# A change to a kernel

A Trainium2 kernel in raw Bass for eight cores. Each change is traced through the code before it is run; then its result is given, and at the end why.

## The inputs

From the reference program:

~~~python
kernel_name = 'mk_conv_attn_hybrid_d4_conv_nchw256_r2_7b7df3'
~~~

The reference program's inputs, by name, type and shape, before any split over the cores:

~~~text
x: float32 [4, 128, 32, 32]
L0_conv_w_qkv: float32 [384, 128]
L0_conv_b_qkv: float32 [384]
L1_conv_theta_w: float32 [64, 128]
L1_conv_theta_b: float32 [64]
L1_conv_phi_w: float32 [64, 128]
L1_conv_phi_b: float32 [64]
L1_conv_g_w: float32 [64, 128]
L1_conv_g_b: float32 [64]
L1_conv_W_w: float32 [128, 64]
L1_conv_W_b: float32 [128]
L1_conv_bn_gamma: float32 [128]
L1_conv_bn_beta: float32 [128]
L2_attn_w_qkv: float32 [128, 3072]
L2_attn_w_proj: float32 [1024, 128]
L2_attn_b_proj: float32 [128]
L2_ffn_router_w: float32 [8, 128]
L2_ffn_w1: float32 [8, 128, 128]
L2_ffn_b1: float32 [8, 128]
L2_ffn_w2: float32 [8, 128, 128]
L2_ffn_b2: float32 [8, 128]
L3_attn_W_in: float32 [584, 128]
L3_attn_conv_w: float32 [320, 4]
L3_attn_conv_b: float32 [320]
L3_attn_dt_bias: float32 [8]
L3_attn_A_log: float32 [8]
L3_attn_Dp: float32 [8]
L3_attn_gnorm_w: float32 [256]
L3_attn_norm_w: float32 [128]
L3_attn_W_out: float32 [128, 256]
L3_ffn_Wg: float32 [128, 8]
L3_ffn_bg: float32 [8]
L3_ffn_W1: float32 [8, 128, 512]
L3_ffn_b1: float32 [8, 512]
L3_ffn_W2: float32 [8, 512, 128]
L3_ffn_b2: float32 [8, 128]
~~~

## The kernel

This version passes the check below. Parts that the changes do not touch are left out, as marked.

~~~python
from contextlib import ExitStack
import concourse.bass as bass
from concourse import mybir
ALU = mybir.AluOpType
ACT = mybir.ActivationFunctionType
AX = mybir.AxisListType
F32 = mybir.dt.float32
BF16 = mybir.dt.bfloat16
F32R = mybir.dt.float32r
ds = bass.ds
CORES = 8
P = 128
B, C, HH, WW = 4, 128, 32, 32
N = HH * WW
# ... lines 15 to 28 left out
CI = 64
# ... lines 30 to 32 left out
HALF = N // 2
CL = N // P
OWN0 = CL // 2
BOTH = [slice(0, HALF), slice(HALF, N)]
OWN = [slice(HALF, N)]
E = 8
TOPK = 2
PARTS = 3
DI, DS, NH = 256, 32, 8
HD = DI // NH
CD = DI + 2 * DS
TAPS = 4
RMS_EPS = 1.1920929e-07
def wait(eng, sem, value):
    if value > 0:
        eng.wait_ge(sem, value)
class Chain:
    def __init__(self, eng, sem):
        self.eng, self.sem, self.base, self.n = eng, sem, 0, 0
    def at(self, base):
# ... lines 53 to 57 left out
def build(nc, A, out):
    ctx = ExitStack()
    with ctx:
        def sem(name):
            return ctx.enter_context(nc.semaphore(name))
        def sb(name, shape, dt=F32, where=ctx):
            return where.enter_context(nc.sbuf_tensor(name, shape, dt))
        def sb_top(name, shape, dt=F32, where=ctx):
            return where.enter_context(nc.sbuf_tensor(name, shape, dt, side="right"))
        ps = ctx.enter_context(nc.psum_tensor("ps", [P, 8, 512], F32))
        side = sb("side", [P, 2])
        ident = sb("ident", [P, P])
        identb = sb("identb", [P, P], BF16)
        eps5 = sb("eps5", [P, 1])
# ... lines 72 to 74 left out
        ones = sb("ones", [P, P])
# ... lines 76 to 84 left out
        sz = sb("sz", [P, 2, HALF], where=in_two_parts)
# ... lines 86 to 88 left out
        XN = sb("XN", [P, N])
# ... lines 90 to 94 left out
        XO = sb("XO", [P, N])
# ... lines 96 to 171 left out
        PROB_AT = [sum((i + 5) * P for i in range(s)) for s in range(5)]
        prob2 = sb_top("prob2", [P, PROB_AT[4]], where=sD)
        def prob_keys(s, first, n):
            at = PROB_AT[s % 4] + first * P
# ... lines 176 to 249 left out
        dpar = sb_top("dpar", [P, NH])
        gnw = sb_top("gnw", [P, 2])
        nw = sb_top("nw", [P, 1])
        upto = sb_top("upto", [P, P])
        after = sb_top("after", [P, P])
# ... lines 255 to 260 left out
        wzh = sb_top("wzh", [P, DI], F32R)
        wzl = sb_top("wzl", [P, DI], F32R)
        woutg = sb_top("woutg", [P, 2, P])
        moe2 = Moe("moe2", 4, OWN, [moe1])
        sE = ExitStack()
        xrh = sb("xrh", [P, 2, TAPS - 1 + HALF], F32R, where=sE)
        xrl = sb("xrl", [P, 2, TAPS - 1 + HALF], F32R, where=sE)
        small = {n: sb("ss_" + n, [P, CL, NH], where=sE) for n in
                 ("dtr", "mag", "u", "den", "s", "s2", "poly", "pos", "dt", "a", "wst")}
        ea = sb("ea", [P, NH], where=sE)
        sums = sb("sums", [P, 2, OWN0 + CL // 2, NH], where=sE)
# ... lines 272 to 288 stand in the diff
        gy, gsq, osb = dev, sq, XN[:, 0:HALF]
        sE.close()
        d_x = [sem("d_x0"), sem("d_x1")]
        d_const = sem("d_const")
        d_weights = [sem(f"d_weights{group}") for group in range(6)]
        d_out = sem("d_out")
        stage_end = sem("stage_end")
        dve_chain = sem("dve_chain")
        casts_ready, fill_done = sem("casts_ready"), sem("fill_done")
        block = ctx.enter_context(nc.Block())
        gst_ready, gst_mm, gstd_ready, xpad_ready, pj0_mm, pj0_out = (sem(n) for n in (
            "gst_ready", "gst_mm", "gstd_ready", "xpad_ready", "pj0_mm", "pj0_out"))
        qm_ready, s0_ready, sub_done, exp_done, rsum0_ready, norm0_done, upd_ready = (sem(n) for n in (
            "qm_ready", "s0_ready", "sub_done", "exp_done", "rsum0_ready", "norm0_done", "upd_ready"))
        pt_mm, pt_out, v0_mm, v0_out, pv0_done, od_out, x0_done = (sem(n) for n in (
            "pt_mm", "pt_out", "v0_mm", "v0_out", "pv0_done", "od_out", "x0_done"))
        th_mm, th_out, pg_mm, pg_out, pg_ready, gT_mm, gT_out = (sem(n) for n in (
            "th_mm", "th_out", "pg_mm", "pg_out", "pg_ready", "gT_mm", "gT_out"))
        f_mm, f_max, f_exp, rsum1_ready, p1_norm, t1_mm = (sem(n) for n in (
            "f_mm", "f_max", "f_exp", "rsum1_ready", "p1_norm", "t1_mm"))
        d_phi = [sem(f"d_phi{b}") for b in range(B)]
        p1_out = [sem("p1_out0"), sem("p1_out1")]
        wy_mm, wy_out, bstd_ready, bn_ready, bn_out = (sem(n) for n in (
            "wy_mm", "wy_out", "bstd_ready", "bn_ready", "bn_out"))
        mean_mm, sq_done, var_mm, std_done, xn_done, xh_done = (sem(n) for n in (
            "mean_mm", "sq_done", "var_mm", "std_done", "xn_done", "xh_done"))
        centre_ready = sem("centre_ready")
        rstd_ready, rb_mm, rms_std, rms_ready, rms_mm = (sem(n) for n in (
            "rstd_ready", "rb_mm", "rms_std", "rms_ready", "rms_mm"))
        w3_mm, pc_mm, pc_out, pc_low = (sem(n) for n in ("w3_mm", "pc_mm", "pc_out", "pc_low"))
        sc_mm, mx_done, ex_done, rc_done, nm_done = (sem(n) for n in ("sc_mm", "mx_done", "ex_done", "rc_done", "nm_done"))
        t_mm = [sem("t_mm0"), sem("t_mm1")]
        t_out = [sem("t_out0"), sem("t_out1")]
        t_low = [sem("t_low0"), sem("t_low1")]
        pv_mm, xo_done = sem("pv_mm"), sem("xo_done")
        w3h_ready, w3l_ready = sem("w3h_ready"), sem("w3l_ready")
        lg_mm, lsub_ready, ex_ready, wp_ready, wT_mm, wT_out = (sem(n) for n in (
            "lg_mm", "lsub_ready", "ex_ready", "wp_ready", "wT_mm", "wT_out"))
        xl_done, hw_out, hh_out, pool_chain = (sem(n) for n in ("xl_done", "hw_out", "hh_out", "pool_chain"))
        up_mm, g_out, h_out, cb_mm, cb_out, dn_mm, yw_out, xa_done, xa_start, wh_out, wl_out, b2_ready = (sem(n) for n in (
            "up_mm", "g_out", "h_out", "cb_mm", "cb_out", "dn_mm", "yw_out", "xa_done", "xa_start", "wh_out",
            "wl_out", "b2_ready"))
        xr_ready, xrh_done, xrl_done, lead_ready, wk_ready, wkh_ready, wkl_ready, cb_ready, d_cb = (sem(n) for n in (
# ... lines 332 to 343 stand in the diff
            eng.drain().then_inc(stage_end, 1)
            if meanwhile:
                meanwhile()
            eng.wait_ge(stage_end, ENGINES * (k + 1))
        W_CONST = [(ident, "ident"), (side, "side")]
        W_STAGE1 = [(w0, "w0"), (b0, "b0"), (group4, "group4"), (hmask, "hmask"),
                    (parity, "parity")]
        W_STAGE2 = [(thw, "thw"), (pgw, "pgw"), (ww[CI:2 * CI, :], "ww"), (thb, "thb"), (pgb, "pgb"), (wb, "wb"), (bng, "bng"), (self_, "sel"), (tie, "tie")]
# ... lines 352 to 369 left out
        def turns(s):
            t = tile_of(s)[2]
            return [(s % 2, 0, t + 1)] if t < 4 else [(0, 0, 4), (1, 4, t - 3)]
# ... lines 373 to 384 left out
        MADE = FIRST_MADE + [piece for s in range(TILES) for piece in made_at(s)]
# ... lines 386 to 404 left out
        def _(sp):
# ... lines 406 to 408 left out
            sp.dma_start(X[:, 0:N], A["x"][0]).then_inc(d_x[0], 16)
# ... lines 410 to 413 left out
            for b in range(1, B):
                sp.dma_start(X[:, b * N:(b + 1) * N], A["x"][b]).then_inc(d_x[1], 16)
# ... lines 416 to 436 left out
        def _(pe):
            def stage1():
# ... lines 439 to 447 left out
                def project(b, n):
                    bank = 6 + n % 2
                    kind, piece = PIECE_ORDER[n][0], int(PIECE_ORDER[n][1])
                    wait(pe, w3l_ready, 2 * (b - 1))
                    wait(pe, xpad_ready, 2 * b + (1 if kind == "q" else 2))
                    wait(pe, pj0_out, PIECES * b + n - 1)
                    if kind == "k":
                        mm = pe.matmul(ps[:, bank, 0:SIDE * WIN], w0[:, P:2 * P],
                                       xband[:, b % 2, 2 * piece, :, :].rearrange("p x y -> p (x y)"), start=True, stop=True)
                        if piece == KPIECES - 1:
                            mm = pe.matmul(ps[:, bank, SIDE * WIN:SIDE * (WIN + BS)].rearrange("p (x y) -> p x y", y=BS),
                                           w0[:, P:2 * P], xband[:, b % 2, NB - 1, :, BS:WIN], start=True, stop=True)
                    else:
                        for m in range(4):
                            mm = pe.matmul(ps[:, bank, m * P:(m + 1) * P].rearrange("p (x y) -> p x y", y=BS), w0[:, 0:P],
                                           xband[:, b % 2, 4 * piece + m, 2:2 + WW, 2:2 + BS], start=True, stop=True)
                    mm.then_inc(pj0_mm, 1)
# ... lines 465 to 534 left out
            def idle(n, bank):
                for m in range(n):
                    pe.matmul(ps[:, bank, :].rearrange("p (m q) -> p m q", q=P), identb[:], identb[:].unsqueeze(1).broadcast_to([P, 4, P]),
                              start=True, stop=True)
            def stage2(k):
# ... lines 540 to 546 left out
                def project(s):
                    wait(pe, pg_out, s - 3)
                    pe.matmul(ps[:, 2 + s % 4, :], pgw[:], X[:, s * TT:(s + 1) * TT], start=True, stop=True).then_inc(pg_mm, 1)
# ... lines 550 to 556 left out
                def scores(u):
# ... lines 558 to 561 left out
                    for i in range(2):
                        for hf, keys in enumerate((pg, phi_low)):
                            rows = slice(hf * CI, (hf + 1) * CI)
# ... lines 565 to 604 left out
            def norm(c, k, src, cols, rms=False, moe=None):
# ... lines 606 to 621 left out
                def spread(dst, inverses, i):
                    for m in range(tiles):
                        mm = pe.matmul(ps[:, dst, m * P:(m + 1) * P], inverses[:, i, m:m + 1].broadcast_to([P, P]), ident[:],
                                       start=True, stop=True)
                    return mm
# ... lines 627 to 636 left out
                if moe:
                    for i, x in enumerate(cols):
                        pe.wait_ge(xn_done, NORM_OUT[c] + i + 1)
                        for m in range(tiles):
                            at = i * tiles + m
# ... lines 642 to 647 left out
            def stage3(k):
                pe.wait_ge(w3l_ready, 4)
                pe.wait_ge(casts_ready, 3)
                def make(n):
                    kind, what, bank = MADE[n]
# ... lines 653 to 655 left out
                    if kind == "q":
                        hf, g = divmod(what, H2)
                        part, x, at = g // 4, BOTH[hf], slice(g % 4 * P, (g % 4 + 1) * P)
# ... lines 659 to 728 left out
            def experts1(m, k):
# ... lines 730 to 738 left out
                def spread(u):
                    t, e = divmod(u, E)
                    wait(pe, hw_out, u - 1)
                    if u < 2:
                        pe.wait_ge(wT_out, u + 1)
                    pe.matmul(ps[:, 6 + u % 2, :], sel[:, e, :], m.wT[:, t * TT:(t + 1) * TT], start=True, stop=True).then_inc(cb_mm, 1)
# ... lines 745 to 774 left out
            def experts2(m, k):
# ... lines 776 to 785 left out
                def spread(e):
                    wait(pe, cb_out, e - 1)
                    pe.matmul(ps[:, 6 + e % 2, :], sel[:, e, :], m.wT[:], start=True, stop=True).then_inc(cb_mm, 1)
# ... lines 789 to 813 left out
            def stage5(k):
# ... lines 815 to 820 left out
                def conv(i):
                    c, m = divmod(i, OWN0)
                    width = DI + DS if c == 0 else CD
                    if i == 0:
                        pe.wait_ge(xrl_done, 1)
                        pe.wait_ge(lead_ready, 1)
                        pe.wait_ge(wkl_ready, 1)
                        pe.wait_ge(d_cb, 16 * PARTS)
                    if i == OWN0:
                        pe.wait_ge(xrh_done, 3)
                        pe.wait_ge(xrl_done, 3)
                    wait(pe, silu_ready, i - 1)
                    dst = ps[:, 1 + i % 2, 0:width]
                    pe.matmul(dst, ones3[:], cbr[:, 0:width], start=True, stop=False)
                    for tap in range(TAPS):
                        x = slice(m * P + tap, (m + 1) * P + tap)
                        mm = in_parts(pe, dst, xrh[:, c, x], xrl[:, c, x], wkh[:, tap, 0:width], wkl[:, tap, 0:width],
                                      start=False, stop=(tap == TAPS - 1))
                    mm.then_inc(cv_mm, 1)
                def decays():
                    pe.wait_ge(a_ready, 1)
                    a = small["a"]
                    pe.matmul(ps[:, 0, 0:OWN0 * NH], upto[:], a[:, OWN0:CL, :].rearrange("p c h -> p (c h)"), start=True, stop=True)
                    pe.matmul(ps[:, 0, OWN0 * NH:2 * OWN0 * NH], ones[:], a[:, OWN0:CL, :].rearrange("p c h -> p (c h)"),
                              start=True, stop=True)
                    to_end = ps[:, 0, CL * NH:2 * CL * NH]
                    pe.matmul(to_end, after[:], a[:].rearrange("p c h -> p (c h)"), start=True, stop=False)
                    for n in range(1, OWN0):
                        mm = pe.matmul(to_end[:, 0:(OWN0 - n) * NH], ones[:], a[:, n:OWN0, :].rearrange("p c h -> p (c h)"),
                                       start=False, stop=(n == OWN0 - 1))
# ... lines 851 to 870 stand in the diff
                                h = 4 * r + q
# ... lines 872 to 974 stand in the diff
            norm(0, 2, XO, BOTH)
            stage3(3)
            norm(1, None, XO, BOTH, moe=moe1)
            experts1(moe1, 4)
            norm(2, None, XO, BOTH, rms=True)
            stage5(5)
            norm(3, None, XO, OWN, moe=moe2)
            experts2(moe2, 6)
        @block.vector
        def _(dve):
            link = Chain(dve, dve_chain)
            def stage1():
# ... lines 987 to 995 left out
                def group_vars(k, images):
# ... lines 997 to 1000 left out
                    dve.tensor_tensor(gvar[:, images], gdev[:, images], gmv[:, images, 1], ALU.add).then_inc(gst_ready, 1)
# ... lines 1002 to 1027 left out
                def invert(n):
# ... lines 1029 to 1031 left out
                    dve.reciprocal(sum0[:, n % 2, :], sum0[:, n % 2, :]).then_inc(rsum0_ready, 1)
# ... lines 1033 to 1060 left out
            def stage2(k):
# ... lines 1062 to 1108 left out
                for i in range(NB):
                    dve.wait_ge(bn_out, i * P // TT + 1)
                    x = slice(i * P, (i + 1) * P)
                    hf, part, at = i // 4, i // 2 % 2, slice(i % 2 * P, (i % 2 + 1) * P)
# ... lines 1113 to 1157 left out
            def stage3(k):
                wait_loaded(dve, 2)
                def low_piece(n):
                    kind, what, bank = MADE[n]
# ... lines 1162 to 1212 left out
            def router(m, group):
# ... lines 1214 to 1233 left out
                inverse = m.top[:].unsqueeze(2).broadcast_to([P, cl, E])
# ... lines 1235 to 1269 left out
            def experts2(m, k):
# ... lines 1271 to 1275 left out
                def weigh(e):
# ... lines 1277 to 1279 left out
                    dve.scalar_tensor_tensor(m.yw[:, e % 2, :], ps[:, 4 + e % 2, :], m.b2[:, e:e + 1], m.cb[:, e % 2, :],
                                             ALU.add, ALU.mult).then_inc(yw_out, 1)
# ... lines 1282 to 1290 left out
                dve.tensor_tensor(x, x, m.yw[:, (E - 1) % 2, :], ALU.add).then_inc(xa_done, 1)
                end_stage(dve, k)
            def conv_weights():
                wait_loaded(dve, MAMBA)
                dve.tensor_tensor(wk[:], cwb[:], wx[:].unsqueeze(1).broadcast_to([P, TAPS, CD]), ALU.mult).then_inc(wk_ready, 1)
# ... lines 1296 to 1300 left out
            def low_weights2(first, last):
                m = moe2
                for n in range(first, last):
                    e, j = divmod(n, 2)
                    l, w, h = ((m.w1l, m.w1, m.w1h), (m.w2l, m.w2, m.w2h))[j]
                    dve.wait_ge(wh_out, m.w0 + n + 1)
                    low(dve, l[:, e, :], w[:, e, :], h[:, e, :]).then_inc(wl_out, 1)
            def stage5(k):
# ... lines 1309 to 1315 left out
                link(dve.tensor_scalar(v["den"], v["u"], 2.0, None, ALU.add))
                link(dve.reciprocal(v["den"], v["den"]))
                link(dve.tensor_tensor(v["s"], v["u"], v["den"], ALU.mult))
                link(dve.tensor_tensor(v["s2"], v["s"], v["s"], ALU.mult))
                terms = 9
                link(dve.tensor_scalar(v["poly"], v["s2"], 1.0 / (2 * terms + 1), None, ALU.mult))
                for n in range(terms - 1, 0, -1):
                    link(dve.scalar_tensor_tensor(v["poly"], v["poly"], 1.0 / (2 * n + 1), v["s2"], ALU.add, ALU.mult))
                link(dve.scalar_tensor_tensor(v["poly"], v["poly"], 1.0, v["s"], ALU.add, ALU.mult))
# ... lines 1325 to 1390 stand in the diff
            norm(0, 2, XO, BOTH, XN)
            stage3(3)
            norm(1, None, XO, BOTH, XN, moe=moe1)
            experts1(moe1, 4)
            norm(2, None, XO, BOTH, xr, rms=True)
            stage5(5)
            norm(3, None, XO, OWN, XN, moe=moe2)
            experts2(moe2, 6)
        @block.scalar
        def _(act):
            def stage1():
# ... lines 1402 to 1408 left out
                def copy_piece(b, n):
                    bank = 6 + n % 2
# ... lines 1411 to 1425 left out
                def copy_probT(n):
                    wait(act, pt_mm, n + 1)
                    wait(act, pv0_done, n - 1)
                    act.activation(probT[:, n % 2, :, :].rearrange("p m q -> p (m q)"), ps[:, 2, :], ACT.Copy).then_inc(pt_out, 1)
                def exps(n):
                    wait(act, sub_done, n + 1)
                    pr = prob[:, n % 4, :, :].rearrange("p j k -> p (j k)")
                    act.activation(pr, pr, ACT.Exp).then_inc(exp_done, 1)
                def copy_values(n):
                    wait(act, v0_mm, n + 1)
                    wait(act, pv0_done, n - 1)
                    act.activation(vw[:, n % 2, :, :].rearrange("p m c -> p (m c)"), ps[:, 3, :], ACT.Copy).then_inc(v0_out, 1)
# ... lines 1438 to 1448 left out
                act.activation(identb[:], ident[:], ACT.Copy).then_inc(casts_ready, 1)
                act.activation(wmask[:], wmaskf[:], ACT.Copy).then_inc(casts_ready, 1)
                for m in range(4):
                    copy_piece(0, m)
                for n in range(GROUPS + LAG0 + 1):
# ... lines 1454 to 1465 left out
                    if n in FOLD_AT:
                        for j in range(2):
                            k = 2 * FOLD_AT.index(n) + j
                            act.wait_ge(w3_mm, k + 1)
                            act.activation(w3h[:, k, :], ps[:, 6 + j, :], ACT.Copy).then_inc(w3h_ready, 1)
# ... lines 1471 to 1474 left out
            def early_sqrt():
                act.activation(warm[:, 0:1], eps5[:], ACT.Sqrt)
            def stage2(k):
# ... lines 1478 to 1485 left out
                def exps(s):
                    act.wait_ge(f_max, s + 1)
                    wait(act, t1_mm, 2 * (s - 1))
                    wait(act, p1_norm, s - 1)
                    for t in range(4):
                        act.activation(prob1[:, s % 2, t, :], ps[:, 2 * (s % 2) + t // 2, t % 2 * MK:(t % 2 + 1) * MK], ACT.Exp,
                                       bias=negmax1[:, s % 2, t:t + 1], accum_out=sum1[:, s % 2, t:t + 1]).then_inc(f_exp, 1)
# ... lines 1493 to 1559 left out
            def high_weights2(first, last):
                m = moe2
                if first == 0:
                    wait_loaded(act, MOE2)
                for n in range(first, last):
                    e, j = divmod(n, 2)
                    w, h = ((m.w1, m.w1h), (m.w2, m.w2h))[j]
                    act.activation(h[:, e, :], w[:, e, :], ACT.Copy).then_inc(wh_out, 1)
# ... lines 1568 to 1573 left out
            def stage3(k):
                def copy_piece(n):
                    kind, what, bank = MADE[n]
# ... lines 1577 to 1584 left out
                def exps(s):
                    hf, g, t = tile_of(s)
                    wait(act, mx_done, s + 1)
                    if s >= 4:
                        for bank, first, n in turns(s - 4):
                            wait(act, t_mm[bank], turned(bank, s - 4))
                    banks = ps[:, s % 4:s % 4 + 1, :] if hf == 0 else ps[:, 2 * (s % 2):2 * (s % 2) + 2, :]
                    act.activation(prob_keys(s, 0, t + 1), banks.rearrange("p b k -> p (b k)")[:, 0:(t + 1) * P], ACT.Exp,
                                   bias=nmax2[:, s % 8:s % 8 + 1], accum_out=sum2[:, s % 4:s % 4 + 1]).then_inc(ex_done, 1)
                def copy_probT(s):
                    u, q = s // 4, slice(s % 4 * P, (s % 4 + 1) * P)
                    wait(act, pv_mm, u - 1)
                    for bank, first, n in turns(s):
                        wait(act, t_mm[bank], turned(bank, s))
                        turn = ps[:, 4 + bank, 0:n * P].rearrange("p (m q) -> p m q", q=P)
                        act.activation(pTh[:, u % 2, first:first + n, q], turn, ACT.Copy).then_inc(t_out[bank], 1)
# ... lines 1601 to 1613 left out
            def router(m):
                act.wait_ge(lsub_ready, m.n0 + 1)
                act.activation(m.ex[:], m.w[:], ACT.Exp).then_inc(ex_ready, 1)
# ... lines 1617 to 1620 left out
            def experts1(m, k):
                router(m)
                def gelu(u):
# ... lines 1624 to 1626 left out
                    act.activation(m.h[:, u % 8, :], ps[:, u % 4, :], ACT.Gelu, bias=m.b1[:, e, 0:1]).then_inc(g_out, 1)
                def high_h(u):
                    act.wait_ge(hw_out, u + 1)
                    wait(act, dn_mm, u - 3)
                    act.activation(m.hh[:, u % 4, :], m.h[:, u % 8, :], ACT.Copy).then_inc(hh_out, 1)
# ... lines 1632 to 1641 left out
            def experts2(m, k):
# ... lines 1643 to 1645 left out
                def up(j):
# ... lines 1647 to 1651 left out
                    act.activation(m.hh[:, j % 8, :], ps[:, j % 4, :], ACT.Gelu, bias=m.b1[:, e, f:f + 1]).then_inc(g_out, 1)
                def copy_spread(e):
                    act.wait_ge(cb_mm, m.u0 + e + 1)
                    wait(act, yw_out, e - 1)
                    act.activation(m.cb[:, e % 2, :], ps[:, 6 + e % 2, :], ACT.Copy).then_inc(cb_out, 1)
# ... lines 1657 to 1664 left out
            def stage5(k):
                v = {n: t[:].rearrange("p c h -> p (c h)") for n, t in small.items()}
                act.wait_ge(nm_ready, 1)
                act.activation(v["u"], v["mag"], ACT.Exp).then_inc(u_ready, 1)
                def silu(i):
                    width = DI + DS if i < OWN0 else CD
                    act.wait_ge(cv_mm, i + 1)
                    act.activation(xs[:, i, 0:width], ps[:, 1 + i % 2, 0:width], ACT.Silu).then_inc(silu_ready, 1)
                def gate(r):
                    act.wait_ge(z_mm, r + 1)
                    act.activation(sz[:, r, :], ps[:, 5, :], ACT.Silu).then_inc(sz_out, 1)
# ... lines 1676 to 1723 stand in the diff
            norm(0, 2, XO, BOTH)
            stage3(3)
            norm(1, None, XO, BOTH, moe=moe1)
            experts1(moe1, 4)
            norm(2, None, XO, BOTH, rms=True)
            stage5(5)
            norm(3, None, XO, OWN, moe=moe2)
            experts2(moe2, 6)
        @block.gpsimd
        def _(pool):
# ... lines 1734 to 1795 left out
            def experts1(m, k):
                pool.wait_ge(wp_ready, 1)
                pool.tensor_tensor(XO[:], XO[:], XN[:], ALU.add).then_inc(xa_start, 1)
# ... lines 1799 to 1804 left out
            def experts2(m, k):
                x = XO[:, m.cols[0]]
                for e in range(E - 1):
                    pool.wait_ge(yw_out, e + 1)
                    wait(pool, xa_done, e)
                    pool.tensor_tensor(x, x, m.yw[:, e % 2, :], ALU.add).then_inc(xa_done, 1)
                end_stage(pool, k)
            def stage5(k):
                for part in (xrh, xrl):
                    ins = pool.tensor_scalar(part[:, 0, 0:TAPS - 1], ident[:, 0:TAPS - 1], 0.0, None, ALU.mult)
                ins.then_inc(lead_ready, 1)
# ... lines 1816 to 1864 stand in the diff
            pool.memset(ones3[:], 1.0)
            pool.memset(rmsbias[:], RMS_EPS * 1e-5)
            pool.memset(eps5[:], 1e-5).then_inc(fill_done, 1)
            stage1()
            stage2(1)
            norm(2)
            stage3(3)
# ... lines 1872 to 1938 left out
    for core in range(CORES):
# ... lines 1940 to 1953 left out
~~~

## The check

Each version is built for the chip and then run in the instruction-level simulator with its race detector on. The run must end, and the outputs must be finite and agree with the reference within bounds. A version can fail by a data race, a semaphore race, a deadlock, NaN or inf, wrong values, a read of memory that it has not written, or a refusal by the build. The simulator fills memory that was never written with NaN and refuses most reads of bytes that still belong to an earlier tile.

## Change 1, to the kernel above

~~~diff
--- before.py
+++ after.py
@@ -272,17 +272,14 @@
         etg = sb("etg", [P, OWN0, 2, 4], where=sE)
         etc = sb("etc", [P, OWN0, 2], where=sE)
         xs = sb("xs", [P, CL, CD], where=sE)
-        au = sb("au", [P, 2, NH, P], where=sE)
-        le = sb("le", [P, 2, NH, P], where=sE)
+        le = sb("le", [P, OWN0, NH, P], where=sE)
         gm = sb("gm", [P, 2, P], where=sE)
-        mm2 = sb("mm2", [P, 2, NH, P], where=sE)
-        ce = sb("ce", [P, 2, NH, DS], where=sE)
-        bT = sb("bT", [DS, 2, P], where=sE)
-        cT = sb("cT", [DS, 2, P], where=sE)
+        ce = sb("ce", [P, OWN0, NH, DS], where=sE)
+        bcT = sb("bcT", [DS, 2, 2, P], where=sE)
         ceT = sb("ceT", [P, OWN0, 2, P], where=sE)
-        xw = sb("xw", [P, 4, DI], where=sE)
-        xdt = sb("xdt", [P, 2, DI], where=sE)
-        xd = sb("xd", [P, 2, DI], where=sE)
+        xw = sb("xw", [P, CL - 1, DI], where=sE)
+        xdt = sb("xdt", [P, OWN0, DI], where=sE)
+        xd = sb("xd", [P, OWN0, DI], where=sE)
         st = sb("st", [P, OWN0, 2, HD], where=sE)
         gstd2 = sb("gstd2", [P, OWN0], where=sE)
         yrs = sb("yrs", [P, OWN0], where=sE)
@@ -332,12 +329,13 @@
             "xr_ready", "xrh_done", "xrl_done", "lead_ready", "wk_ready", "wkh_ready", "wkl_ready", "cb_ready", "d_cb"))
         dt_mm, nm_ready, u_ready, a_ready, cum_mm, dec_ready, wst_ready = (sem(n) for n in (
             "dt_mm", "nm_ready", "u_ready", "a_ready", "cum_mm", "dec_ready", "wst_ready"))
-        cv_mm, silu_ready, z_mm, sz_out, xw_ready, ns_mm, st_ready, xd_ready, ce_ready, au_ready = (sem(n) for n in (
-            "cv_mm", "silu_ready", "z_mm", "sz_out", "xw_ready", "ns_mm", "st_ready", "xd_ready", "ce_ready", "au_ready"))
-        tb_mm, tb_out, gt_mm, gm_out, ld_mm, le_out, m_ready, yd_mm, y_out, ysq_done, wo_mm, ssq_mm = (sem(n) for n in (
-            "tb_mm", "tb_out", "gt_mm", "gm_out", "ld_mm", "le_out", "m_ready", "yd_mm", "y_out", "ysq_done", "wo_mm", "ssq_mm"))
-        ystd_ready, yrs_ready, ys_mm, osb_out, own_ready = (sem(n) for n in (
-            "ystd_ready", "yrs_ready", "ys_mm", "osb_out", "own_ready"))
+        cv_mm, silu_ready, z_mm, sz_out, xw_ready, xwv_ready, ns_mm, st_ready, xd_ready, ce_ready, au_ready = (sem(n) for n in (
+            "cv_mm", "silu_ready", "z_mm", "sz_out", "xw_ready", "xwv_ready", "ns_mm", "st_ready", "xd_ready", "ce_ready", "au_ready"))
+        tb_mm, tb_out, ct_mm, ct_out, gt_mm, gm_out, ld_mm, le_out, m_ready, yd_mm, y_out, ysq_done = (sem(n) for n in (
+            "tb_mm", "tb_out", "ct_mm", "ct_out", "gt_mm", "gm_out", "ld_mm", "le_out", "m_ready", "yd_mm", "y_out", "ysq_done"))
+        tail_mm, tail_out, yrs_ready, ys_mm, own_ready = (sem(n) for n in (
+            "tail_mm", "tail_out", "yrs_ready", "ys_mm", "own_ready"))
+        LD_BANK, Y_BANK, TAIL_BANK = (6, 1, 6, 1), (6, 3, 6, 3), (1, 2, 7, 5)
         FIRST, OTHERS = slice(0, 1), slice(1, B)
         ENGINES = 4
         def end_stage(eng, k, meanwhile=None):
@@ -851,20 +849,25 @@
                     mm.then_inc(cum_mm, 1)
                 def segment_sums(j):
                     pe.wait_ge(au_ready, j + 1)
-                    wait(pe, le_out, j)
+                    if j == 1:
+                        pe.wait_ge(silu_ready, CL)
+                    wait(pe, le_out, j - 1)
                     for g in range(2):
-                        mm = pe.matmul(ps[:, 6 + g, :], after[:], au[:, j % 2, 4 * g:4 * g + 4, :].rearrange("p h t -> p (h t)"),
+                        mm = pe.matmul(ps[:, LD_BANK[j] + g, :], after[:], le[:, j, 4 * g:4 * g + 4, :].rearrange("p h t -> p (h t)"),
                                        start=True, stop=True)
                     mm.then_inc(ld_mm, 1)
                 def gate(r):
                     if r == 0:
                         pe.wait_ge(xr_ready, 3)
+                        pe.wait_ge(xrh_done, 3)
+                        pe.wait_ge(xrl_done, 3)
                     wait(pe, sz_out, r)
                     own = slice(TAPS - 1, TAPS - 1 + HALF)
                     in_parts(pe, ps[:, 5, :], wzh[:, r * P:(r + 1) * P], wzl[:, r * P:(r + 1) * P], xrh[:, 1, own], xrl[:, 1, own])\
                         .then_inc(z_mm, 1)
                 def state_of_half():
-                    pe.wait_ge(xw_ready, OWN0)
+                    pe.wait_ge(xwv_ready, 2)
+                    pe.wait_ge(xw_ready, 2)
                     for r in range(2):
                         for i in range(OWN0):
                             for q in range(4):
@@ -872,103 +875,116 @@
                                 mm = pe.matmul(ps[q * DS:(q + 1) * DS, 0, 128 + r * HD:128 + (r + 1) * HD], xs[:, i, DI:DI + DS],
                                                xw[:, i, h * HD:(h + 1) * HD], start=(i == 0), stop=(i == OWN0 - 1))
                     mm.then_inc(ns_mm, 1)
-                def state_of_chunk(j):
-                    pe.wait_ge(xw_ready, OWN0 + j + 1)
-                    pe.wait_ge(st_ready, j + 1)
-                    for r in range(2):
-                        for q in range(4):
-                            h = 4 * r + q
-                            mm = pe.matmul(ps[q * DS:(q + 1) * DS, 0, 128 + r * HD:128 + (r + 1) * HD], xs[:, OWN0 + j, DI:DI + DS],
-                                           xw[:, j, h * HD:(h + 1) * HD], start=True, stop=True)
+                def states_of_chunks():
+                    pe.wait_ge(xw_ready, 5)
+                    pe.wait_ge(le_out, 3)
+                    for j in range(OWN0 - 1):
+                        for r in range(2):
+                            for q in range(4):
+                                h, at = 4 * r + q, (2 * j + r) * HD
+                                mm = pe.matmul(ps[q * DS:(q + 1) * DS, 7, at:at + HD], xs[:, OWN0 + j, DI:DI + DS],
+                                               xw[:, OWN0 + j, h * HD:(h + 1) * HD], start=True, stop=True)
                     mm.then_inc(ns_mm, 1)
                 def turns(j):
-                    pe.wait_ge(ce_ready, j + 1)
+                    pe.wait_ge(silu_ready, OWN0 + j + 1)
                     wait(pe, tb_out, j)
-                    pe.transpose(ps[0:2 * DS, 3, 0:P], xs[:, OWN0 + j, DI:CD], ident[:])
-                    for r in range(2):
-                        mm = pe.transpose(ps[:, 3, (r + 1) * P:(r + 2) * P], ce[:, j % 2, 4 * r:4 * r + 4, :].rearrange("p h n -> p (h n)"),
-                                          ident[:])
+                    for n in range(2):
+                        mm = pe.transpose(ps[0:DS, 3, n * P:(n + 1) * P], xs[:, OWN0 + j, DI + n * DS:DI + (n + 1) * DS], ident[:])
                     mm.then_inc(tb_mm, 1)
                 def products(j):
                     pe.wait_ge(tb_out, j + 1)
                     wait(pe, gm_out, j)
-                    pe.matmul(ps[:, 4, 0:P], bT[:, j % 2, :], cT[:, j % 2, :], start=True, stop=True).then_inc(gt_mm, 1)
+                    pe.matmul(ps[:, 4, 0:P], bcT[:, j % 2, 0, :], bcT[:, j % 2, 1, :], start=True, stop=True).then_inc(gt_mm, 1)
+                def state_turns(pair):
+                    pe.wait_ge(ce_ready, 2 * pair + 2)
+                    if pair == 0:
+                        pe.wait_ge(sz_out, 2)
+                    else:
+                        pe.wait_ge(gm_out, OWN0)
+                    for m in range(2):
+                        for r in range(2):
+                            at = (2 * m + r) * P
+                            mm = pe.transpose(ps[:, 5 - pair, at:at + P],
+                                              ce[:, 2 * pair + m, 4 * r:4 * r + 4, :].rearrange("p h n -> p (h n)"), ident[:])
+                    mm.then_inc(ct_mm, 1)
                 def outputs(j):
-                    p = j % 2
-                    pe.wait_ge(silu_ready, CL)
+                    bank = Y_BANK[j]
                     pe.wait_ge(xd_ready, j + 1)
                     pe.wait_ge(m_ready, j + 1)
                     pe.wait_ge(st_ready, j + 1)
-                    pe.wait_ge(tb_out, j + 1)
+                    pe.wait_ge(ct_out, j // 2 + 1)
+                    if j == 0:
+                        pe.wait_ge(le_out, 3)
+                    if j == 1:
+                        pe.wait_ge(tb_out, OWN0)
                     wait(pe, y_out, j - 1)
                     for r in range(2):
                         cols = slice(r * P, (r + 1) * P)
-                        pe.matmul(ps[:, 1 + p, cols], xd[:, p, cols], ident[:], start=True, stop=False)
+                        pe.matmul(ps[:, bank, cols], xd[:, j, cols], ident[:], start=True, stop=False)
                         for q in range(4):
                             h = 4 * r + q
-                            pe.matmul(ps[q * HD:(q + 1) * HD, 1 + p, cols], xdt[:, p, h * HD:(h + 1) * HD], mm2[:, p, h, :],
+                            pe.matmul(ps[q * HD:(q + 1) * HD, bank, cols], xdt[:, j, h * HD:(h + 1) * HD], le[:, j, h, :],
                                       start=False, stop=False)
                         for q in range(4):
                             rows = slice(q * DS, (q + 1) * DS)
-                            mm = pe.matmul(ps[q * HD:(q + 1) * HD, 1 + p, cols], st[rows, j, r, :], ceT[rows, j, r, :],
+                            mm = pe.matmul(ps[q * HD:(q + 1) * HD, bank, cols], st[rows, j, r, :], ceT[rows, j, r, :],
                                            start=False, stop=True)
                     mm.then_inc(yd_mm, 1)
-                def project(j):
+                def tail(j):
+                    bank = TAIL_BANK[j]
                     pe.wait_ge(y_out, j + 1)
-                    pe.wait_ge(sz_out, 2)
+                    pe.wait_ge(ysq_done, j + 1)
+                    if j == 0:
+                        pe.wait_ge(le_out, OWN0)
                     x = slice(j * P, (j + 1) * P)
                     for r in range(2):
-                        mm = pe.matmul(ps[:, 5, x], woutg[:, r, :], gy[:, r, x], start=(r == 0), stop=(r == 1))
-                    mm.then_inc(wo_mm, 1)
-                def square_sums(j):
-                    pe.wait_ge(ysq_done, j + 1)
-                    pe.wait_ge(gm_out, OWN0)
-                    x = slice(j * P, (j + 1) * P)
+                        pe.matmul(ps[:, bank, 2 * P:2 * P + 1], gsq[:, r, x], ones[:, 0:1], start=(r == 0), stop=(r == 1))
                     for r in range(2):
-                        mm = pe.matmul(ps[:, 4, P + j:P + j + 1], gsq[:, r, x], ones[:, 0:1], start=(r == 0), stop=(r == 1))
-                    mm.then_inc(ssq_mm, 1)
-                for i in range(OWN0):
+                        mm = pe.matmul(ps[:, bank, 0:P], woutg[:, r, :], gy[:, r, x], start=(r == 0), stop=(r == 1))
+                    mm.then_inc(tail_mm, 1)
+                def spread(j):
+                    pe.wait_ge(yrs_ready, j + 1)
+                    pe.wait_ge(tail_out, j + 1)
+                    pe.matmul(ps[:, TAIL_BANK[j], P:2 * P], yrs[:, j:j + 1].broadcast_to([P, P]), ident[:], start=True, stop=True)\
+                      .then_inc(ys_mm, 1)
+                for i in range(3):
                     conv(i)
+                gate(0)
+                conv(3)
+                gate(1)
                 decays()
+                conv(4)
+                conv(5)
                 segment_sums(0)
-                conv(4)
-                gate(0)
-                conv(5)
-                gate(1)
-                state_of_half()
                 turns(0)
                 conv(6)
                 products(0)
                 turns(1)
                 conv(7)
                 products(1)
+                turns(2)
                 segment_sums(1)
-                state_of_chunk(0)
-                turns(2)
+                turns(3)
                 products(2)
+                segment_sums(2)
+                state_of_half()
+                products(3)
+                segment_sums(3)
+                states_of_chunks()
+                state_turns(0)
                 outputs(0)
-                segment_sums(2)
-                state_of_chunk(1)
-                turns(3)
-                products(3)
+                state_turns(1)
                 outputs(1)
-                project(0)
-                segment_sums(3)
-                state_of_chunk(2)
-                square_sums(0)
+                tail(0)
                 outputs(2)
-                project(1)
-                square_sums(1)
+                tail(1)
+                spread(0)
                 outputs(3)
-                project(2)
-                square_sums(2)
-                project(3)
-                square_sums(3)
-                pe.wait_ge(yrs_ready, 1)
-                for j in range(OWN0):
-                    mm = pe.matmul(ps[:, 3, j * P:(j + 1) * P], yrs[:, j:j + 1].broadcast_to([P, P]), ident[:], start=True, stop=True)
-                mm.then_inc(ys_mm, 1)
-                idle(5, 0)
+                tail(2)
+                spread(1)
+                tail(3)
+                spread(2)
+                spread(3)
                 end_stage(pe, k)
             stage1()
             stage2(1)
@@ -1325,66 +1341,88 @@
                 link(dve.scalar_tensor_tensor(v["dt"], v["poly"], 2.0, v["pos"], ALU.mult, ALU.add))
                 dve.scalar_tensor_tensor(small["a"][:], small["dt"][:], -1.0,
                                          ea[:].unsqueeze(1).broadcast_to([P, CL, NH]), ALU.mult, ALU.mult).then_inc(a_ready, 1)
+                def steps(j):
+                    dve.tensor_tensor(le[:, j, :, :], upto[:].unsqueeze(1).broadcast_to([P, NH, P]),
+                                      small["a"][:, OWN0 + j, :].unsqueeze(2).broadcast_to([P, NH, P]), ALU.mult).then_inc(au_ready, 1)
                 def masked(j):
                     dve.wait_ge(gt_mm, j + 1)
                     wait(dve, m_ready, j - 1)
                     dve.tensor_tensor(gm[:, j % 2, :], ps[:, 4, 0:P], upto[:], ALU.mult).then_inc(gm_out, 1)
                 def decayed(j):
-                    p = j % 2
                     dve.wait_ge(le_out, j + 1)
                     dve.wait_ge(gm_out, j + 1)
-                    wait(dve, yd_mm, j - 1)
-                    dve.tensor_tensor(mm2[:, p, :, :], le[:, p, :, :], gm[:, p, :].unsqueeze(1).broadcast_to([P, NH, P]),
+                    dve.tensor_tensor(le[:, j, :, :], le[:, j, :, :], gm[:, j % 2, :].unsqueeze(1).broadcast_to([P, NH, P]),
                                       ALU.mult).then_inc(m_ready, 1)
+                def weigh_state(i):
+                    dve.tensor_tensor(xw[:, i, :].rearrange("p (h d) -> p h d", d=HD), xs[:, i, 0:DI].rearrange("p (h d) -> p h d", d=HD),
+                                      small["wst"][:, i, :].unsqueeze(2).broadcast_to([P, NH, HD]), ALU.mult).then_inc(xwv_ready, 1)
                 def advance(j):
-                    dve.wait_ge(ns_mm, j + 2)
                     dve.wait_ge(st_ready, j + 1)
                     for r in range(2):
                         ins = dve.scalar_tensor_tensor(st[:, j + 1, r, :], st[:, j, r, :], etc[:, j, r:r + 1],
-                                                       ps[:, 0, 128 + r * HD:128 + (r + 1) * HD], ALU.mult, ALU.add)
+                                                       ps[:, 7, (2 * j + r) * HD:(2 * j + r + 1) * HD], ALU.mult, ALU.add)
                     ins.then_inc(st_ready, 1)
                 def gated(j):
                     dve.wait_ge(yd_mm, j + 1)
                     dve.wait_ge(sz_out, 2)
                     x = slice(j * P, (j + 1) * P)
-                    dve.tensor_tensor(gy[:, :, x], ps[:, 1 + j % 2, 0:2 * P].rearrange("p (r t) -> p r t", r=2), sz[:, :, x], ALU.mult)\
+                    dve.tensor_tensor(gy[:, :, x], ps[:, Y_BANK[j], 0:2 * P].rearrange("p (r t) -> p r t", r=2), sz[:, :, x], ALU.mult)\
                        .then_inc(y_out, 1)
-                low_weights2(0, 6)
+                def inverse(j):
+                    dve.wait_ge(tail_out, j + 1)
+                    dve.reciprocal(yrs[:, j:j + 1], gstd2[:, j:j + 1]).then_inc(yrs_ready, 1)
+                def added(j):
+                    dve.wait_ge(ys_mm, j + 1)
+                    x = slice(j * P, (j + 1) * P)
+                    x_own = XO[:, HALF + j * P:HALF + (j + 1) * P]
+                    link(dve.tensor_tensor(osb[:, x], osb[:, x], ps[:, TAIL_BANK[j], P:2 * P], ALU.mult))
+                    dve.tensor_tensor(x_own, x_own, osb[:, x], ALU.add)
+                steps(0)
+                low_weights2(0, 3)
+                for j in range(1, OWN0):
+                    steps(j)
+                low_weights2(3, 6)
+                masked(0)
+                low_weights2(6, 8)
+                masked(1)
                 dve.wait_ge(dec_ready, 1)
                 dve.tensor_tensor(v["wst"], sums[:, 1, :, :].rearrange("p c h -> p (c h)"), v["dt"], ALU.mult).then_inc(wst_ready, 1)
+                dve.wait_ge(wst_ready, 1)
+                weigh_state(0)
+                weigh_state(1)
                 link(dve.tensor_tensor(etg[:], sums[:, 0, OWN0:2 * OWN0, :].rearrange("p c (r q) -> p c r q", q=4),
                                        hsel[:].unsqueeze(1).unsqueeze(1).broadcast_to([P, OWN0, 2, 4]), ALU.mult))
                 link(dve.tensor_reduce(etc[:], etg[:], AX.X, ALU.add))
-                low_weights2(6, 9)
+                decayed(0)
+                masked(2)
                 dve.wait_ge(ns_mm, 1)
                 dve.tensor_scalar(st[:, 0, :, :].rearrange("p r d -> p (r d)"), ps[:, 0, 128:128 + 2 * HD], side[:, 0:1], None, ALU.mult)\
                    .then_inc(st_ready, 1)
-                masked(0)
-                decayed(0)
-                masked(1)
-                low_weights2(9, 12)
+                decayed(1)
+                masked(3)
+                dve.wait_ge(ns_mm, 2)
                 advance(0)
-                decayed(1)
-                masked(2)
+                decayed(2)
+                advance(1)
+                decayed(3)
+                advance(2)
+                gated(0)
+                low_weights2(8, 10)
+                dve.wait_ge(own_ready, 1)
+                gated(1)
+                inverse(0)
+                low_weights2(10, 12)
+                gated(2)
+                inverse(1)
+                added(0)
                 low_weights2(12, 14)
-                gated(0)
-                advance(1)
-                decayed(2)
-                masked(3)
+                gated(3)
+                inverse(2)
+                added(1)
                 low_weights2(14, 2 * E)
-                gated(1)
-                advance(2)
-                decayed(3)
-                gated(2)
-                gated(3)
-                dve.wait_ge(ystd_ready, 1)
-                dve.reciprocal(yrs[:], gstd2[:]).then_inc(yrs_ready, 1)
-                dve.wait_ge(own_ready, 1)
-                dve.wait_ge(osb_out, 1)
-                dve.wait_ge(ys_mm, 1)
-                link(dve.tensor_tensor(osb, osb, ps[:, 3, :], ALU.mult))
-                x_own = XO[:, HALF:N]
-                dve.tensor_tensor(x_own, x_own, osb, ALU.add)
+                inverse(3)
+                added(2)
+                added(3)
                 end_stage(dve, k)
             stage1()
             stage2(1)
@@ -1676,48 +1714,58 @@
                 def copy_turns(j):
                     act.wait_ge(tb_mm, j + 1)
                     wait(act, gt_mm, j - 1)
-                    p = j % 2
-                    act.activation(bT[:, p, :], ps[0:DS, 3, 0:P], ACT.Copy)
-                    act.activation(cT[:, p, :], ps[DS:2 * DS, 3, 0:P], ACT.Copy)
-                    act.activation(ceT[:, j, :, :].rearrange("p r t -> p (r t)"), ps[:, 3, P:3 * P], ACT.Copy).then_inc(tb_out, 1)
+                    act.activation(bcT[:, j % 2, :, :].rearrange("p n t -> p (n t)"), ps[0:DS, 3, 0:2 * P], ACT.Copy).then_inc(tb_out, 1)
+                def copy_state_turns(pair):
+                    act.wait_ge(ct_mm, pair + 1)
+                    act.activation(ceT[:, 2 * pair:2 * pair + 2, :, :].rearrange("p j r t -> p (j r t)"), ps[:, 5 - pair, :], ACT.Copy)\
+                       .then_inc(ct_out, 1)
                 def exps(j):
                     act.wait_ge(ld_mm, j + 1)
-                    wait(act, m_ready, j - 1)
-                    act.activation(le[:, j % 2, :, :].rearrange("p h t -> p (h t)"), ps[:, 6:8, :].rearrange("p b t -> p (b t)"), ACT.Exp)\
+                    bank = LD_BANK[j]
+                    act.activation(le[:, j, :, :].rearrange("p h t -> p (h t)"), ps[:, bank:bank + 2, :].rearrange("p b t -> p (b t)"), ACT.Exp)\
                        .then_inc(le_out, 1)
                 def square(j):
                     act.wait_ge(y_out, j + 1)
                     x = slice(j * P, (j + 1) * P)
                     act.activation(gsq[:, :, x], gy[:, :, x], ACT.Square).then_inc(ysq_done, 1)
-                for i in range(OWN0):
+                def tail(j):
+                    bank = TAIL_BANK[j]
+                    act.wait_ge(tail_mm, j + 1)
+                    act.activation(gstd2[:, j:j + 1], ps[:, bank, 2 * P:2 * P + 1], ACT.Sqrt, bias=eps5[:], scale=1.0 / DI)
+                    act.activation(osb[:, j * P:(j + 1) * P], ps[:, bank, 0:P], ACT.Copy).then_inc(tail_out, 1)
+                for i in range(3):
                     silu(i)
                     high_weights2(2 + 2 * i, 4 + 2 * i)
+                gate(0)
+                silu(3)
+                high_weights2(8, 10)
+                gate(1)
+                silu(4)
+                high_weights2(10, 12)
+                silu(5)
+                high_weights2(12, 14)
+                copy_turns(0)
+                silu(6)
+                high_weights2(14, 2 * E)
+                copy_turns(1)
+                silu(7)
+                copy_turns(2)
                 act.wait_ge(cum_mm, 1)
                 act.activation(sums[:].rearrange("p s c h -> p (s c h)"), ps[:, 0, 0:2 * CL * NH], ACT.Exp).then_inc(dec_ready, 1)
                 exps(0)
-                silu(4)
-                gate(0)
-                silu(5)
-                gate(1)
-                copy_turns(0)
-                silu(6)
-                copy_turns(1)
-                silu(7)
+                copy_turns(3)
                 exps(1)
-                high_weights2(10, 13)
-                copy_turns(2)
                 exps(2)
-                high_weights2(13, 2 * E)
-                copy_turns(3)
+                exps(3)
+                copy_state_turns(0)
+                copy_state_turns(1)
+                early_sqrt()
                 square(0)
-                exps(3)
-                early_sqrt()
-                for j in range(1, OWN0):
-                    square(j)
-                act.wait_ge(ssq_mm, OWN0)
-                act.activation(gstd2[:], ps[:, 4, P:P + OWN0], ACT.Sqrt, bias=eps5[:], scale=1.0 / DI).then_inc(ystd_ready, 1)
-                act.wait_ge(wo_mm, OWN0)
-                act.activation(osb, ps[:, 5, :], ACT.Copy).then_inc(osb_out, 1)
+                square(1)
+                for j in range(OWN0):
+                    tail(j)
+                    if j + 2 < OWN0:
+                        square(j + 2)
                 end_stage(act, k)
             stage1()
             stage2(1)
@@ -1816,49 +1864,31 @@
                 pool.wait_ge(xr_ready, 3)
                 x_own = XO[:, HALF:N]
                 pool.tensor_tensor(x_own, x_own, XN[:, HALF:N], ALU.add).then_inc(own_ready, 1)
-                def steps(j):
-                    wait(pool, ld_mm, j - 1)
-                    pool.tensor_tensor(au[:, j % 2, :, :], upto[:].unsqueeze(1).broadcast_to([P, NH, P]),
-                                       small["a"][:, OWN0 + j, :].unsqueeze(2).broadcast_to([P, NH, P]), ALU.mult).then_inc(au_ready, 1)
                 def heads(t):
                     return t.rearrange("p (h d) -> p h d", d=HD)
                 def times(dst, i, w):
                     return pool.tensor_tensor(heads(dst), heads(xs[:, i, 0:DI]), w.unsqueeze(2).broadcast_to([P, NH, HD]), ALU.mult)
                 def weigh_state(i):
-                    pool.wait_ge(silu_ready, i + 1)
-                    if i >= OWN0:
-                        pool.wait_ge(ns_mm, 1)
-                    times(xw[:, i % 4, :], i, small["wst"][:, i, :]).then_inc(xw_ready, 1)
+                    times(xw[:, i, :], i, small["wst"][:, i, :]).then_inc(xw_ready, 1)
                 def weigh_own(j):
-                    p, i = j % 2, OWN0 + j
-                    pool.wait_ge(silu_ready, i + 1)
-                    wait(pool, yd_mm, j - 1)
-                    times(xdt[:, p, :], i, small["dt"][:, i, :])
-                    times(xd[:, p, :], i, dpar[:]).then_inc(xd_ready, 1)
+                    pool.wait_ge(silu_ready, OWN0 + j + 1)
+                    times(xdt[:, j, :], OWN0 + j, small["dt"][:, OWN0 + j, :])
+                    times(xd[:, j, :], OWN0 + j, dpar[:]).then_inc(xd_ready, 1)
                 def weigh_c(j):
-                    pool.wait_ge(silu_ready, OWN0 + j + 1)
-                    wait(pool, tb_mm, j - 1)
-                    pool.tensor_tensor(ce[:, j % 2, :, :], xs[:, OWN0 + j, DI + DS:CD].unsqueeze(1).broadcast_to([P, NH, DS]),
+                    pool.tensor_tensor(ce[:, j, :, :], xs[:, OWN0 + j, DI + DS:CD].unsqueeze(1).broadcast_to([P, NH, DS]),
                                        sums[:, 0, j, :].unsqueeze(2).broadcast_to([P, NH, DS]), ALU.mult).then_inc(ce_ready, 1)
                 pool.wait_ge(a_ready, 1)
-                steps(0)
-                steps(1)
+                for j in range(OWN0):
+                    weigh_own(j)
                 pool.wait_ge(wst_ready, 1)
-                for i in range(OWN0):
-                    weigh_state(i)
+                weigh_state(2)
+                weigh_state(3)
                 weigh_c(0)
                 weigh_c(1)
-                weigh_own(0)
-                weigh_state(4)
-                steps(2)
+                for i in range(OWN0, CL - 1):
+                    weigh_state(i)
                 weigh_c(2)
-                weigh_own(1)
-                weigh_state(5)
-                steps(3)
                 weigh_c(3)
-                weigh_own(2)
-                weigh_state(6)
-                weigh_own(3)
                 end_stage(pool, k)
             pool.memset(avg[:], 1.0 / C)
             pool.memset(ones[:], 1.0)
~~~

### Trace

1. The diff in order.
 - Buffers: `au`, `mm2`, `bT` and `cT` go. `le` and `ce` get 4 slots, `xw` 7, `xdt` and `xd` 4, and `bcT` is new.
 - Semaphores: `xwv_ready`, `ct_mm`, `ct_out`, `tail_mm` and `tail_out` arrive; `wo_mm`, `ssq_mm`, `ystd_ready` and `osb_out` go. New tables are `LD_BANK`, `Y_BANK` and `TAIL_BANK`.
 - PE: segment sums read `le` as input and alternate banks 6-7 and 1-2. Chunk states go to bank 7, state turns to banks 5 and 4, outputs to banks 6 and 3. Tail and spread are per chunk in banks 1, 2, 7, 5.
 - DVE: it takes over `steps(j)`, `weigh_state(0)` and `weigh_state(1)`. The final scaling becomes per chunk.
 - ACT: new `copy_turns`, `copy_state_turns` and `tail`, with a new order.
 - Pool: `steps` and the slot waits go.

2. Space. Per partition, `au`+`le`+`mm2` was 24576 bytes and `le` is now 16384. `ce` grows by 2048, `xw` by 3072, `xdt` and `xd` by 2048 each, and `bcT` equals `bT`+`cT` at 2048. The net is +1024 bytes. The total cannot be formed because allocations are left out. Semaphores grow by one net.

3. Segment-sum banks. Does j=1 overwrite a conv result in banks 1-2? `if j == 1: pe.wait_ge(silu_ready, CL)` waits for all 8 silus. At j=2 banks 6-7 need exps(0), and `wait(pe, le_out, j - 1)` gives le_out>=1. At j=3 the wait is le_out>=2, which covers exps(1) on banks 1-2. Bank 7 in `states_of_chunks` follows `pe.wait_ge(le_out, 3)`. These close.

4. Output banks. `outputs(0)` in bank 6 waits le_out>=3, and `outputs(1)` in bank 3 waits tb_out>=4. `outputs(2)` and `outputs(3)` wait y_out>=1 and >=2, the readers of the earlier bank use. Each r half starts with one full-partition `start=True` matmul, and the bits that this clears belong to columns whose sum is already finished. The chunk-state matmuls each stand alone with start and stop. No sum is lost.

5. Tail banks. Bank 1 waits le_out>=4. Bank 2 was read by the same exps(3). Bank 7 was read last by `advance(2)`, which DVE issues before `gated(0)`; `tail(2)` waits y_out>=3. Bank 5 was read by `copy_state_turns(0)`, and `outputs(0)` waited ct_out>=1. `spread(j)` waits tail_out>=j+1 before it writes beside `osb`'s source. These close.

6. Banks 0, 3, 4 and 5 elsewhere. `state_of_half` rewrites bank 0 after xwv_ready>=2, which DVE reaches only after `dec_ready`, ACT's read of bank 0. `state_turns(0)` waits sz_out>=2 for bank 5, and pair 1 waits gm_out>=4 for bank 4. `turns(j)` waits tb_out>=j on bank 3. No two engines meet.

7. Is there a cycle? DVE `masked(0)` needs gt_mm 1. PE reaches `products(0)` with au_ready 1, silus up to 5 and copy_turns(0), none of which needs DVE beyond `steps(0)`. ACT blocks on cum_mm, incremented earlier. `products(2)` needs gm_out 2, given before DVE waits dec_ready. `products(3)` needs gm_out 3, from `masked(2)` after `decayed(0)` with le_out 1. `states_of_chunks` needs xw_ready 5: Pool gives 2 for chunks 2-3 and 3 for chunks 4-6. DVE's ns_mm>=2 follows `masked(3)`, which needs gt_mm 4, issued before it. ACT's `copy_state_turns(1)` needs `state_turns(1)`, behind `outputs(0)`, which needs only ct_out 1, m_ready 1, st_ready 1 and xd_ready 1. Late on, `tail(0)` gets y_out 1 and ysq_done 1; `inverse(0)` gets tail_out 1; `square(2)` gets y_out 3 from `gated(2)`, which needs `outputs(2)`, issued before `spread(0)`. The last trip ends with ys_mm 4. No cycle.

8. Inputs of moved work. `weigh_state(0)` on DVE reads xs[0] with no silu wait. `masked(1)` waited gt_mm>=2, and PE had passed `conv(7)` with silu_ready>=6 before that product. Pool's `weigh_own(3)` waited silu_ready>=8 before the rest, and wst_ready carries `dec_ready` for `weigh_c`. On DVE, `wst` is followed by an explicit `dve.wait_ge(wst_ready, 1)` before `weigh_state(0)` reads it. That closes.

9. `steps(j)` on DVE. Who orders its read of `small["a"]`? The writer is `dve.scalar_tensor_tensor(small["a"][:], ...).then_inc(a_ready, 1)`, not wrapped in `link`. After it come only function definitions and then `steps(0)`, whose body is `dve.tensor_tensor(le[:, j, :, :], ..., small["a"][:, OWN0 + j, :]..., ALU.mult).then_inc(au_ready, 1)`. No wait on `a_ready` stands on DVE; only PE `decays` and Pool wait for it. Previously `steps` ran on Pool behind `pool.wait_ge(a_ready, 1)`, and the move left that wait behind.

10. Does engine order save it? The Trainium skill's VectorE page says that the per-op drain does not make a same-engine read-after-write safe, with stale reads measured when no semaphore stands between, and names a semaphore or one intervening DVE op as a remedy on silicon. Here neither stands between: `steps(0)` is the very next DVE instruction. The bytes overlap: `a` is written over all CL chunks, and `steps(0)` reads chunk 4. The code around it treats such pairs with `link`, and step 8's pair has its own wait. The pair is unordered on every schedule.

11. Remaining same-engine pairs on DVE. `decayed(j)` reads `gm` after `dve.wait_ge(gm_out, j + 1)`. `advance(j)` waits st_ready>=j+1. `added(j)` uses `link` between its two writes, and `inverse` reads ACT's `gstd2` after tail_out. `etg` to `etc` is linked, and `etc` itself is linked. For `steps(1)` to `steps(3)`, `low_weights2(0, 3)` waits only wh_out, which does not carry a_ready.

12. Weighing. Banks, counts and progress close. The unordered write and read of `small["a"]` on DVE is certain to be present and is met at the start of the new stage-5 section, before any later result matters. A stale `a` would also give wrong values, but a run with race detection should meet the access pair first. The forecast is a data race between the `a` write and `steps(0)`.

Verdict before the run: it fails with a data race (chance of passing: 7 in 100).

### Result

The version failed with a data race.

~~~text
RaceCondition: Single-core race (core 0)
READ(ss_a) without proper synchronization with prior op WRITE(ss_a) which is DVE instruction #645, but this READ is only synchronized with DVE instructions through #644.
Prior Instruction I-5729 : DVE TensorScalarPtr wait:S[dve_chain]>=149 out=[dt.float32@ss_a_set:[[64, 128], [1, 64]]] in=[dt.float32@ss_dt_set:[[64, 128], [1, 64]], -1, dt.float32@ea_set:[[8, 128], [0, 8], [1, 8]]] op0=AluOpType.mult reverse0=False op1=AluOpType.mult reverse1=False apply_transpose=False is_tensor_scalar_addr=False is_scalar_tensor_tensor=True is_tensor_tensor_scan=False negate_second_output=False  update:S[a_ready]++1
Current Instruction I-5730 : DVE TensorTensor out=[dt.float32@le_set:[[4096, 128], [1, 1024]]] in=[dt.float32@upto_set:[[128, 128], [0, 8], [1, 128]], dt.float32@ss_a_set+32:[[64, 128], [1, 8], [0, 128]]] op=AluOpType.mult  update:S[au_ready]++1
~~~

## Trying a fix

Step 9 of the trace found this fault. The message's WRITE(ss_a), I-5729 (DVE #645), is the unlinked producer that raises `a_ready`; I-5730 is `steps(0)`, which reads chunk 4 at offset 32 while synchronized only through #644. One DVE wait on `a_ready` supplies the missing order to all four `steps` calls.

~~~diff
--- before.py
+++ after.py
@@ -1378,4 +1378,5 @@
                     link(dve.tensor_tensor(osb[:, x], osb[:, x], ps[:, TAIL_BANK[j], P:2 * P], ALU.mult))
                     dve.tensor_tensor(x_own, x_own, osb[:, x], ALU.add)
+                dve.wait_ge(a_ready, 1)
                 steps(0)
                 low_weights2(0, 3)
~~~

The write of `small["a"]` raises `a_ready` to 1 on completion, so the wait stands between it and every `steps(j)`. The producer is already issued, so no cycle arises, and no count or buffer size changes. The remaining risk is a second fault hidden behind the first: `gate(0)` now precedes `decays()`, and the lines that order `wzh`, `wzl` and bank 5 are left out. The printed waits otherwise close, so a pass is likely. Chance of passing: 85 in 100.

The patched version passed the check.

The pass confirms that the wait closes the reported pair and that no second fault lay behind it; it does not show chip behaviour, since the patched version was not run on a chip. The patch cures the fault with the producer's own increment. It takes nothing back from the change and shows no other place to mend. The forecast's doubt about `wzh`, `wzl` and bank 5 rested on left-out lines, and the check met no fault there.

## Why change 1 failed

The deciding rule is that program order on VectorE does not order a read after a write. The detector applies it, and the Trainium skill's VectorE page states it for silicon: the drain after each op is not a visibility fence. Before the change, Pool's `pool.wait_ge(a_ready, 1)` stood in front of `steps` and protected its read.

A chip is exposed too: that page reports stale reads between consecutive DVE ops with no semaphore between them. Which elements would be stale here was not run.

The trace in hindsight. Steps 9 and 10 decided it, and both hold. Step 7 is false where it says that `outputs(0)` "needs only ct_out 1, m_ready 1, st_ready 1 and xd_ready 1": the code also has `if j == 0: pe.wait_ge(le_out, 3)`. `exps(2)` supplies that count, so no cycle follows. The recounts of step 2 hold: 1024 bytes more and one semaphore more, net. Step 11, and the contrast drawn in step 10, rested on the left-out body of `Chain`; the `dve_chain` wait printed in the message fits them. The patched version, which differs only by the wait, settles in the simulator the doubts on banks and progress.

To carry over. When work moves from one engine onto the engine that produces its input, check that its read is still ordered after the write, by a wait on the producer's semaphore, by another wait that carries that order or by an explicit drain; queue order on VectorE does not replace these.
